# Setup phase reworked: layer norm applied after the weight product, staged support splitting shared by Vector and GpSimd, unreversed block order, loads moved to the Scalar queue

A Trainium2 kernel in raw Bass, reviewed for correctness before it was run.

## The reference

~~~python
import numpy as np
import jax
import jax.numpy as jnp
def _softmax(x, axis=-1):
    return jax.nn.softmax(x, axis=axis)
def _gelu(x):
    return jax.nn.gelu(x, approximate=True)
def _silu(x):
    return jax.nn.silu(x)
def _sigmoid(x):
    return jax.nn.sigmoid(x)
def _layernorm(x, axis=-1, eps=1e-5):
    m = jnp.mean(x, axis=axis, keepdims=True)
    v = jnp.var(x, axis=axis, keepdims=True)
    return (x - m) / jnp.sqrt(v + eps)
def _scatter_add(tgt, idx, src, axis=0):
    return tgt.at[idx].add(src)
def _segment_sum(src, seg, n):
    return jax.ops.segment_sum(src, seg, n)
kernel_name = 'mk_adj_preln_d1_adj_64_278616'
def setup_inputs(seed: int = 0):
    np.random.seed(seed)
    _w = jnp.asarray
    def _rec_inputs():
        import jax
        import jax.numpy as jnp
        _gk = jax.random.key(seed)
        x = -9.806e-05 + 1 * jax.random.normal(jax.random.fold_in(_gk, 1), (4096, 64), jnp.float32)
        _a = jax.random.bernoulli(jax.random.fold_in(_gk, 2), 0.000976562, (4096, 4096))
        _af = _a.astype(jnp.float32)
        adj = _af
        return x, adj
    x, adj = _rec_inputs()
    def _L0_gnn_setup():
        import jax, jax.numpy as jnp
        import numpy as np
        N, D_IN, D_OUT = (8192, 64, 64)
        MAX_NEIGH = 100
        DECAY = 0.5
        key = jax.random.key(seed)
        k1, k2, k3, k4 = jax.random.split(key, 4)
        stdv = 1.0 / np.sqrt(D_OUT)
        inputs = {'input': jax.random.normal(k1, (N, D_IN), dtype=jnp.float32), 'adj': jax.random.randint(k2, (N, N), 0, 2).astype(jnp.float32), 'weight': jax.random.uniform(k3, (D_IN, D_OUT), minval=-stdv, maxval=stdv, dtype=jnp.float32), 'bias': jax.random.uniform(k4, (D_OUT,), minval=-stdv, maxval=stdv, dtype=jnp.float32)}
        return inputs
    _L0_gnn_all = _L0_gnn_setup()
    _L0_gnn_in = {k: v for k, v in _L0_gnn_all.items() if k in ('weight', 'bias', )}
    del _L0_gnn_all
    return {
        "x": x,
        "adj": adj,
        "L0_gnn_weight": _L0_gnn_in["weight"],
        "L0_gnn_bias": _L0_gnn_in["bias"],
    }
def reference(x, adj, L0_gnn_weight, L0_gnn_bias):
    import jax
    import jax.numpy as jnp
    def _L0_gnn_ref(input, adj, weight, bias):
        import jax, jax.numpy as jnp
        import numpy as np
        N, D_IN, D_OUT = (8192, 64, 64)
        MAX_NEIGH = 100
        DECAY = 0.5
        support = input @ weight
        mask = (adj != 0).astype(support.dtype)
        rank = jnp.cumsum(mask, axis=1)
        deg = rank[:, -1:]
        k = jnp.minimum(deg, float(MAX_NEIGH))
        pos = rank - (deg - k)
        w = mask * jnp.where(pos > 0, DECAY ** (k - pos), 0.0)
        out = w @ support + bias
        return out
    h = jnp.maximum(_layernorm(x, axis=-1), 0.0)
    x = x + _L0_gnn_ref(h, adj, L0_gnn_weight, L0_gnn_bias)
    return x
_drawn_inputs = setup_inputs
def setup_inputs(seed=0):
    import zlib
    import numpy as np
    out = dict(_drawn_inputs(seed))
    spreads = {}
    factors = {}
    for name, (base, spread) in spreads.items():
        noise = np.random.default_rng([zlib.crc32(name.encode()), seed]).standard_normal(out[name].shape)
        drawn = base * np.exp(spread * noise) if base else spread * noise
        out[name] = jnp.asarray(drawn.astype(out[name].dtype))
    for name, factor in factors.items():
        out[name] = (out[name] * factor).astype(out[name].dtype)
    return out
~~~

## The kernel before

This version passed the check below.

~~~python
from contextlib import ExitStack
import concourse.bass as bass
from concourse import mybir
from concourse.alu_op_type import AluOpType as ALU
P = 128
MAX_NEIGH = 100
EPS = 1e-5
PARTS = 3
def decayed_neighbour_layer(nc, x, adj, weight, bias, out):
    F32, BF16, I16 = mybir.dt.float32, mybir.dt.bfloat16, mybir.dt.int16
    ACT = mybir.ActivationFunctionType
    X = mybir.AxisListType.X
    N, D = x.shape
    TILES = 8
    GROUPS = 2
    GT = TILES // GROUPS
    GR = GT * P
    ROWS = TILES * P
    SUPERS = N // ROWS
    BC = P - 1
    BLOCKS = N // BC
    TAIL = N - BLOCKS * BC
    CB = 2
    BUFS = 4
    CHUNKS = BLOCKS // CB
    CW = TAIL + CB * BC
    LB = BUFS * CB
    LOOPS = BLOCKS // LB
    ALL = BLOCKS + 1
    STEPS = GROUPS * ALL
    W3 = PARTS * D
    ONE = 1 << 7
    FULL = MAX_NEIGH * ONE
    SHIFT = 127 - MAX_NEIGH
    XT = N // P
    SETS = [(b, min(8, ALL - b)) for b in range(0, ALL, 8)]
    assert TAIL == 32 and BLOCKS % LB == 0
    ctx = ExitStack()
    with ctx:
        def sb(name, shape, dt):
            return ctx.enter_context(nc.sbuf_tensor(name, shape, dt))
        def sem(name):
            return ctx.enter_context(nc.semaphore(name))
        adj_sb = sb("adj_sb", [P, BUFS, TILES, CW], F32)
        mask_t = sb("mask_t", [P, 2, ROWS], BF16)
        mask_tail = sb("mask_tail", [P, ROWS], BF16)
        wts = sb("wts", [P, 2, ROWS], BF16)
        wts_tail = sb("wts_tail", [P, ROWS], BF16)
        sp = sb("sp", [P, ALL, W3], BF16)
        xs = sb("xs", [P, ALL, D], F32)
        xb = sb("xb", [P, XT * D], F32)
        xc = sb("xc", [P, ALL, D], F32)
        h = sb("h", [P, ALL, D], F32)
        h_t = sb("h_t", [D, ALL, P], F32)
        sup = sb("sup", [P, ALL, D], F32)
        red = sb("red", [P, TILES, D], F32)
        out_sb = sb("out_sb", [P, XT * D], F32)
        stat = sb("stat", [P, 8, ALL], F32)
        bias_sb = sb("bias_sb", [P, D], F32)
        w_sb = sb("w_sb", [D, D], F32)
        ident = sb("ident", [P, P], F32)
        ident_h = sb("ident_h", [P, P], BF16)
        cnt_w = sb("cnt_w", [P, P], BF16)
        cnt_tail = sb("cnt_tail", [P, P], BF16)
        tr_ps = [ctx.enter_context(nc.psum_tensor(f"tr_ps{g}", [P, 1024], BF16)) for g in range(GROUPS)]
        cnt_ps = ctx.enter_context(nc.psum_tensor("cnt_ps", [P, GROUPS, 512], F32))
        acc_ps = ctx.enter_context(nc.psum_tensor("acc_ps", [P, TILES // 2, 512], F32))
        x_zeroed = sem("x_zeroed")
        x_landed = sem("x_landed")
        x_tail_landed = sem("x_tail_landed")
        small_landed = sem("small_landed")
        adj_landed = [sem(f"adj_landed{i}") for i in range(BUFS)]
        out_landed = sem("out_landed")
        const_step = sem("const_step")
        const_ready = sem("const_ready")
        norm_step = sem("norm_step")
        norm_act = sem("norm_act")
        h_transposed = sem("h_transposed")
        ht_ready = sem("ht_ready")
        sup_product = sem("sup_product")
        hi_ready = sem("hi_ready")
        parts_step = sem("parts_step")
        tr_done = sem("tr_done")
        mask_ready = sem("mask_ready")
        carry_ready = sem("carry_ready")
        counted = sem("counted")
        wts_ready = sem("wts_ready")
        product_done = sem("product_done")
        acc_read = sem("acc_read")
        out_ready = sem("out_ready")
        block = ctx.enter_context(nc.Block())
        @block.sync
        def _(sp_):
            by_block = x[TAIL:N, :].rearrange("(b p) d -> p b d", p=BC)
            for p0, p1 in ((0, 112), (112, BC)):
                sp_.dma_start(xs[1 + p0:1 + p1, 0:BLOCKS], by_block[p0:p1]).then_inc(x_landed, 16)
            sp_.wait_ge(x_zeroed, 2)
            sp_.dma_start(xs[0:TAIL, BLOCKS], x[0:TAIL, :]).then_inc(x_tail_landed, 16)
            with sp_.Fori(0, SUPERS) as s:
                row0 = sp_.snap(s * ROWS)
                for c in range(CHUNKS):
                    if c == BUFS - 1:
                        free = STEPS
                    else:
                        free = (STEPS if c >= BUFS else 0) + GROUPS * CB * ((c - BUFS) % CHUNKS + 1)
                    sp_.wait_ge(tr_done, s * STEPS + free)
                    sp_.nop(nofuse=True)
                    hi = N - c * CB * BC
                    lo = 0 if c == CHUNKS - 1 else hi - CB * BC - 1
                    rows = adj[bass.ds(row0, ROWS), lo:hi]
                    sp_.dma_start(adj_sb[:, c % BUFS, :, CW - (hi - lo):CW], rows.rearrange("(t p) c -> p t c", p=P)
                                  ).then_inc(adj_landed[c % BUFS], 16)
            sp_.wait_ge(adj_landed[0], 16 * SUPERS * CHUNKS // BUFS)
            sp_.sem_inc(adj_landed[0], 16)
        @block.gpsimd
        def _(pool):
            pool.memset(xs[:, BLOCKS], 0.0).then_inc(x_zeroed, 1)
            pool.memset(xs[0:1, 0:BLOCKS], 0.0).then_inc(x_zeroed, 1)
            pool.dma_start(w_sb[:], weight).then_inc(small_landed, 16)
            pool.dma_start(bias_sb[:], bias.rearrange("(a d) -> a d", a=1).broadcast_to([P, D])).then_inc(small_landed, 16)
            pool.dma_start(xb[:].rearrange("p (t d) -> p t d", d=D), x.rearrange("(t p) d -> p t d", p=P)
                           ).then_inc(small_landed, 16)
            steps = [0]
            def const(instruction):
                instruction.then_inc(const_step, 1)
                steps[0] += 1
                pool.wait_ge(const_step, steps[0])
            def diagonal(tile, op, fill, base=0):
                n = tile.shape[1]
                const(pool.affine_select(out=tile, in_=tile, compare_op=op, fill=fill, base=base,
                                         pattern=[[-1, n]], channel_multiplier=1))
            const(pool.memset(ident[:], 0.0))
            diagonal(ident[:], ALU.not_equal, 1.0)
            const(pool.memset(ident_h[:], 0.0))
            diagonal(ident_h[:], ALU.not_equal, 1.0)
            const(pool.memset(cnt_w[:], -float(ONE)))
            diagonal(cnt_w[:], ALU.is_gt, 0.0)
            diagonal(cnt_w[:], ALU.not_equal, float(FULL))
            const(pool.memset(cnt_w[0:1, :], -1.0))
            const(pool.memset(cnt_w[:, 0:1], float(ONE)))
            const(pool.memset(cnt_w[0:1, 0:1], 1.0))
            const(pool.memset(cnt_tail[:], -float(ONE)))
            diagonal(cnt_tail[:], ALU.is_gt, 0.0)
            diagonal(cnt_tail[:], ALU.not_equal, float(FULL))
            const(pool.memset(cnt_tail[TAIL:TAIL + 1, :], -1.0))
            const(pool.memset(cnt_tail[:, TAIL:P], 0.0))
            const(pool.memset(mask_tail[:], 0.0))
            pool.sem_inc(const_ready, 1)
            with pool.Fori(0, SUPERS) as s:
                row0, col0 = pool.snap(s * ROWS), pool.snap(s * (TILES * D))
                pool.wait_ge(out_ready, s + 2)
                pool.nop(nofuse=True)
                pool.dma_start(out[bass.ds(row0, ROWS), :].rearrange("(t p) d -> p t d", p=P),
                               out_sb[:, bass.ds(col0, TILES * D)].rearrange("p (t d) -> p t d", d=D)
                               ).then_inc(out_landed, 16)
            pool.wait_ge(out_landed, 16 * SUPERS)
        @block.scalar
        def _(act):
            act.wait_ge(norm_step, 3)
            act.activation(h[:], xc[:], ACT.Square).then_inc(norm_act, 1)
            act.wait_ge(norm_step, 5)
            act.activation(stat[:, 3], stat[:, 2], ACT.Sqrt).then_inc(norm_act, 1)
            done = 0
            for e, (b0, nb) in enumerate(SETS):
                for b in range(b0, b0 + nb, 4):
                    n = min(4, b0 + nb - b)
                    done += 1
                    act.wait_ge(h_transposed, done)
                    act.activation(h_t[:, b:b + n], acc_ps[0:D, (b - b0) // 4, 0:n * P].rearrange("p (t r) -> p t r", r=P),
                                   ACT.Relu).then_inc(ht_ready, 1)
                act.wait_ge(sup_product, e + 1)
                act.activation(sp[:, b0:b0 + nb, 0:D], acc_ps[:, 2 + e % 2, 0:nb * D].rearrange("p (b d) -> p b d", d=D),
                               ACT.Copy, scale=float(2 ** SHIFT)).then_inc(hi_ready, 1)
            with act.Fori(0, SUPERS) as s:
                def encode(n, t, dst):
                    for g in range(GROUPS):
                        act.wait_ge(counted, s * STEPS + n * GROUPS + g + 1)
                        cols = slice(g * GR, (g + 1) * GR)
                        act.activation(dst[:, cols].bitcast(I16), cnt_ps[0:dst.shape[0], g], ACT.Relu
                                       ).then_inc(wts_ready, 1)
                with act.Fori(0, LOOPS) as q:
                    for t in range(LB):
                        encode(q * LB + t, t, wts[:, t % 2])
                encode(BLOCKS, 0, wts_tail[:])
        @block.vector
        def _(dve):
            dve.sem_inc(mask_ready, GROUPS)
            dve.sem_inc(acc_read, TILES // 2)
            dve.sem_inc(out_ready, 1)
            def group(tile, g):
                return tile[:, g * GR:(g + 1) * GR]
            def masks(base, n, t, g):
                dve.wait_ge(tr_done, base + (STEPS + n * GROUPS + g + 1))
                dst, rows = (mask_tail, TAIL) if t is None else (mask_t[:, t % 2], P)
                dve.tensor_scalar(dst[0:rows, g * GR:(g + 1) * GR], tr_ps[g][0:rows, 0:GR], 0.0, None, ALU.not_equal
                                  ).then_inc(mask_ready, 1)
            def carry(base, n, t, g, tail=False):
                dve.wait_ge(mask_ready, base + ((n + 2) * GROUPS + g + 1))
                dve.wait_ge(wts_ready, base + (n * GROUPS + g + 1))
                dst = mask_tail[TAIL:TAIL + 1] if tail else mask_t[0:1, (t + 1) % 2]
                dve.tensor_scalar(dst[:, g * GR:(g + 1) * GR], wts[0:1, t % 2, g * GR:(g + 1) * GR].bitcast(I16),
                                  float(FULL), None, ALU.min).then_inc(carry_ready, 1)
            def no_carry(g):
                dve.memset(mask_t[0:1, 0, g * GR:(g + 1) * GR], 0.0).then_inc(carry_ready, 1)
            dve.wait_ge(x_landed, 32)
            dve.wait_ge(x_tail_landed, 16)
            dve.tensor_reduce(stat[:, 0], xs[:], X, ALU.add).then_inc(norm_step, 1)
            dve.wait_ge(norm_step, 1)
            dve.tensor_scalar(stat[:, 1], stat[:, 0], 1.0 / D, None, ALU.mult).then_inc(norm_step, 1)
            dve.wait_ge(norm_step, 2)
            dve.tensor_tensor(xc[:], xs[:], per_row(stat[:, 1], D), ALU.subtract).then_inc(norm_step, 1)
            dve.wait_ge(norm_act, 1)
            dve.tensor_reduce(stat[:, 0], h[:], X, ALU.add).then_inc(norm_step, 1)
            dve.wait_ge(norm_step, 4)
            dve.tensor_scalar(stat[:, 2], stat[:, 0], 1.0 / D, EPS, ALU.mult, ALU.add).then_inc(norm_step, 1)
            dve.wait_ge(norm_act, 2)
            dve.reciprocal(stat[:, 4], stat[:, 3]).then_inc(norm_step, 1)
            dve.wait_ge(norm_step, 6)
            dve.tensor_tensor(stat[:, 5], stat[:, 4], stat[:, 4], ALU.mult).then_inc(norm_step, 1)
            dve.wait_ge(norm_step, 7)
            dve.tensor_tensor(stat[:, 6], stat[:, 5], stat[:, 2], ALU.mult).then_inc(norm_step, 1)
            dve.wait_ge(norm_step, 8)
            dve.tensor_scalar(stat[:, 5], stat[:, 6], -0.5, 1.5, ALU.mult, ALU.add).then_inc(norm_step, 1)
            dve.wait_ge(norm_step, 9)
            dve.tensor_tensor(stat[:, 7], stat[:, 5], stat[:, 4], ALU.mult).then_inc(norm_step, 1)
            dve.wait_ge(norm_step, 10)
            dve.tensor_tensor(h[:], xc[:], per_row(stat[:, 7], D), ALU.mult).then_inc(norm_step, 1)
            for e, (b0, nb) in enumerate(SETS):
                blk = slice(b0, b0 + nb)
                dve.wait_ge(hi_ready, e + 1)
                dve.tensor_scalar(sup[:, blk], acc_ps[:, 2 + e % 2, 0:nb * D].rearrange("p (b d) -> p b d", d=D),
                                  float(2 ** SHIFT), None, ALU.mult).then_inc(parts_step, 1)
                dve.wait_ge(parts_step, 4 * e + 1)
                dve.tensor_tensor(sup[:, blk], sup[:, blk], sp[:, blk, 0:D], ALU.subtract).then_inc(parts_step, 1)
                dve.wait_ge(parts_step, 4 * e + 2)
                dve.tensor_copy(sp[:, blk, D:2 * D], sup[:, blk]).then_inc(parts_step, 1)
                dve.wait_ge(parts_step, 4 * e + 3)
                dve.tensor_tensor(sp[:, blk, 2 * D:W3], sup[:, blk], sp[:, blk, D:2 * D], ALU.subtract
                                  ).then_inc(parts_step, 1)
            dve.wait_ge(const_ready, 1)
            for t in range(2):
                for g in range(GROUPS):
                    masks(0, t, t, g)
            for g in range(GROUPS):
                dve.wait_ge(mask_ready, GROUPS + g + 1)
                no_carry(g)
            dve.wait_ge(small_landed, 48)
            x3 = xb[:].rearrange("p (t d) -> p t d", d=D)
            dve.tensor_tensor(x3, x3, bias_sb[:].unsqueeze(1).broadcast_to([P, XT, D]), ALU.add).then_inc(norm_step, 1)
            with dve.Fori(0, SUPERS) as s:
                base = s * STEPS
                with dve.Fori(0, LOOPS - 1) as q:
                    inner = base + q * (LB * GROUPS)
                    for t in range(LB):
                        for g in range(GROUPS):
                            carry(inner, t, t, g)
                            masks(inner, t + 2, t, g)
                for t in range(LB):
                    n = BLOCKS - LB + t
                    for g in range(GROUPS):
                        carry(base, n, t, g, tail=t == LB - 1)
                        if t < LB - 2:
                            masks(base, n + 2, t, g)
                        elif t == LB - 2:
                            masks(base, BLOCKS, None, g)
                        else:
                            masks(base, ALL, 0, g)
                for g in range(GROUPS):
                    dve.wait_ge(mask_ready, base + (STEPS + GROUPS + g + 1))
                    no_carry(g)
                for g in range(GROUPS):
                    masks(base, ALL + 1, 1, g)
                cols = bass.ds(dve.snap(s * (TILES * D)), TILES * D)
                dve.wait_ge(product_done, s + 1)
                dve.wait_ge(out_ready, s + 1)
                for a in range(TILES // 2):
                    dve.tensor_reduce(red[:, 2 * a:2 * a + 2],
                                      acc_ps[:, a, 0:2 * W3].rearrange("p (t k d) -> p t d k", t=2, d=D),
                                      X, ALU.add).then_inc(acc_read, 1)
                dve.wait_ge(acc_read, s * (TILES // 2) + TILES)
                dve.tensor_tensor(out_sb[:, cols], red[:].rearrange("p t d -> p (t d)"), xb[:, cols], ALU.add
                                  ).then_inc(out_ready, 1)
        @block.tensor
        def _(pe):
            pe.sem_inc(tr_done, STEPS)
            pe.wait_ge(norm_step, 11)
            pe.wait_ge(const_ready, 1)
            pe.wait_ge(small_landed, 48)
            evacuated = 0
            for e, (b0, nb) in enumerate(SETS):
                if e:
                    pe.wait_ge(ht_ready, evacuated)
                for b in range(b0, b0 + nb, 4):
                    n = min(4, b0 + nb - b)
                    for t in range(n):
                        src = h[:, BLOCKS - 1 - (b + t) if b + t < BLOCKS else BLOCKS]
                        last = pe.transpose(acc_ps[0:D, (b - b0) // 4, t * P:(t + 1) * P], src, ident[:])
                    last.then_inc(h_transposed, 1)
                    evacuated += 1
                pe.wait_ge(ht_ready, evacuated)
                if e >= 2:
                    pe.wait_ge(hi_ready, e - 1)
                    pe.wait_ge(parts_step, 4 * (e - 2) + 1)
                for t in range(nb):
                    last = pe.matmul(acc_ps[:, 2 + e % 2, t * D:(t + 1) * D], h_t[:, b0 + t], w_sb[:],
                                     start=True, stop=True)
                last.then_inc(sup_product, 1)
            def transpose(base, landed, n, t, g):
                if t is not None and t % CB == 0 and g == 0:
                    pe.wait_ge(adj_landed[t // CB], landed)
                pe.wait_ge(mask_ready, base + (n * GROUPS + g + 1))
                if t is None:
                    buf, col = BUFS - 1, 0
                else:
                    buf, col = t // CB, TAIL - 1 + (CB - 1 - t % CB) * BC
                for i in range(GT):
                    words = adj_sb[:, buf, g * GT + i, col:col + P].bitcast(BF16).rearrange("p (c h) -> p c h", h=2)
                    last = pe.transpose(tr_ps[g][:, i * P:(i + 1) * P], words[:, :, 1], ident_h[:])
                last.then_inc(tr_done, 1)
            def count(base, n, t, g):
                pe.wait_ge(carry_ready, base + (n * GROUPS + g + 1))
                if t is None:
                    mm = pe.matmul(cnt_ps[:, g], cnt_tail[:], mask_tail[:, g * GR:(g + 1) * GR],
                                   start=True, stop=True)
                else:
                    mm = pe.matmul(cnt_ps[:, g], cnt_w[:], mask_t[:, t % 2, g * GR:(g + 1) * GR],
                                   start=True, stop=True)
                mm.then_inc(counted, 1)
            def product(o, t, g, first=False):
                for i in range(g * GT, (g + 1) * GT):
                    if t is None:
                        lhs, rhs = wts_tail[:, i * P:(i + 1) * P], sp[:, o]
                    else:
                        lhs, rhs = wts[:, t % 2, i * P:(i + 1) * P], sp[:, o]
                    last = pe.matmul(acc_ps[:, i // 2, (i % 2) * W3:(i % 2 + 1) * W3], lhs, rhs,
                                     start=first and i % 2 == 0, stop=True, skip_group_check=True)
                return last
            for t in range(2):
                for g in range(GROUPS):
                    transpose(0, 16, t, t, g)
            pe.wait_ge(parts_step, 4 * len(SETS))
            with pe.Fori(0, SUPERS) as s:
                base = s * STEPS
                lands = s * (16 * CHUNKS // BUFS)
                for t in range(LB):
                    if t == 1:
                        pe.wait_ge(acc_read, s * (TILES // 2) + TILES // 2)
                    for g in range(GROUPS):
                        count(base, t, t, g)
                        if t:
                            product(t - 1, t - 1, g, first=t == 1)
                        transpose(base, lands + (16 if t + 2 < LB else 32), t + 2, (t + 2) % LB, g)
                with pe.Fori(1, LOOPS - 1) as q:
                    inner = base + q * (LB * GROUPS)
                    for t in range(LB):
                        for g in range(GROUPS):
                            count(inner, t, t, g)
                            product(q * LB + (t - 1), t - 1, g)
                            transpose(inner, lands + q * 16 + (16 if t + 2 < LB else 32), t + 2, (t + 2) % LB, g)
                for t in range(LB):
                    n = BLOCKS - LB + t
                    for g in range(GROUPS):
                        count(base, n, t, g)
                        product(n - 1, t - 1, g)
                        if t < LB - 2:
                            transpose(base, lands + 16 * LOOPS, n + 2, t + 2, g)
                        elif t == LB - 2:
                            transpose(base, None, BLOCKS, None, g)
                        else:
                            transpose(base, lands + 16 * (LOOPS + 1), ALL, 0, g)
                for g in range(GROUPS):
                    count(base, BLOCKS, None, g)
                    product(BLOCKS - 1, LB - 1, g)
                    transpose(base, None, ALL + 1, 1, g)
                for g in range(GROUPS):
                    pe.wait_ge(wts_ready, base + (STEPS - GROUPS + g + 1))
                    last = product(BLOCKS, None, g)
                last.then_inc(product_done, 1)
def per_row(ap, n):
    return ap.unsqueeze(2).broadcast_to([ap.shape[0], ap.shape[1], n])
_INS = ["x", "adj", "L0_gnn_weight", "L0_gnn_bias"]
def kernel(**inputs):
    import numpy as np
    import concourse.bacc as bacc
    from concourse.bass_utils import run_bass_kernel_spmd as run
    nc = bacc.Bacc("TRN2", target_bir_lowering=False, num_devices=1)
    arrays, args = {}, []
    for name in _INS:
        a = np.ascontiguousarray(inputs[name])
        arrays[f"in_{name}"] = a
        args.append(nc.dram_tensor(f"in_{name}", a.shape, mybir.dt.from_np(a.dtype), kind="ExternalInput").ap())
    args.append(nc.dram_tensor("out_x", inputs["x"].shape, mybir.dt.float32, kind="ExternalOutput").ap())
    decayed_neighbour_layer(nc, *args)
    return run(nc, [arrays], core_ids=[0]).results[0]["out_x"]
~~~

## The change

The change shortens the time before the main adjacency loop starts. Transposes and the weight product run on the centred rows, and the positive row factor 1/std (with the 2^27 scale) is multiplied in afterwards, so TensorE can run while the variance is still being computed. Support blocks are produced in the order the main loop consumes them. VectorE splits the first eight into three bf16 parts, GpSimd splits the rest behind the running loop, and TensorE waits for each set only when it needs it.

~~~diff
--- before.py
+++ after.py
@@ -32,9 +32,10 @@
     ONE = 1 << 7
     FULL = MAX_NEIGH * ONE
     SHIFT = 127 - MAX_NEIGH
     XT = N // P
-    SETS = [(b, min(8, ALL - b)) for b in range(0, ALL, 8)]
+    SETS = [(b, LB) for b in range(BLOCKS - LB, -1, -LB)] + [(BLOCKS, 1)]
+    HALVES = [(b, LB // 2) for b in range(BLOCKS - LB // 2, -1, -LB // 2)] + [(BLOCKS, 1)]
     assert TAIL == 32 and BLOCKS % LB == 0
     ctx = ExitStack()
     with ctx:
         def sb(name, shape, dt):
@@ -49,9 +50,9 @@
         sp = sb("sp", [P, ALL, W3], BF16)
         xs = sb("xs", [P, ALL, D], F32)
         xb = sb("xb", [P, XT * D], F32)
         xc = sb("xc", [P, ALL, D], F32)
-        h = sb("h", [P, ALL, D], F32)
+        sq = sb("sq", [P, ALL, D], F32)
         h_t = sb("h_t", [D, ALL, P], F32)
         sup = sb("sup", [P, ALL, D], F32)
         red = sb("red", [P, TILES, D], F32)
         out_sb = sb("out_sb", [P, XT * D], F32)
@@ -71,16 +72,20 @@
         small_landed = sem("small_landed")
         adj_landed = [sem(f"adj_landed{i}") for i in range(BUFS)]
         out_landed = sem("out_landed")
         const_step = sem("const_step")
+        ident_ready = sem("ident_ready")
         const_ready = sem("const_ready")
+        w_landed = sem("w_landed")
         norm_step = sem("norm_step")
-        norm_act = sem("norm_act")
-        h_transposed = sem("h_transposed")
+        root_ready = sem("root_ready")
+        xc_transposed = sem("xc_transposed")
         ht_ready = sem("ht_ready")
         sup_product = sem("sup_product")
-        hi_ready = sem("hi_ready")
-        parts_step = sem("parts_step")
+        sup_ready = sem("sup_ready")
+        split_step = [sem("split_step0"), sem("split_step1")]
+        first_parts_ready = sem("first_parts_ready")
+        more_parts_ready = sem("more_parts_ready")
         tr_done = sem("tr_done")
         mask_ready = sem("mask_ready")
         carry_ready = sem("carry_ready")
         counted = sem("counted")
@@ -88,8 +93,21 @@
         product_done = sem("product_done")
         acc_read = sem("acc_read")
         out_ready = sem("out_ready")
         block = ctx.enter_context(nc.Block())
+        def split(eng, who, e, k):
+            step = split_step[who]
+            blk = slice(SETS[e][0], sum(SETS[e]))
+            eng.wait_ge(sup_ready, e + 1)
+            eng.tensor_tensor(sup[:, blk], sup[:, blk], per_row(stat[:, 7, blk], D), ALU.mult).then_inc(step, 1)
+            eng.wait_ge(step, 4 * k + 1)
+            eng.tensor_copy(sp[:, blk, 0:D], sup[:, blk]).then_inc(step, 1)
+            eng.wait_ge(step, 4 * k + 2)
+            eng.tensor_tensor(sup[:, blk], sup[:, blk], sp[:, blk, 0:D], ALU.subtract).then_inc(step, 1)
+            eng.wait_ge(step, 4 * k + 3)
+            eng.tensor_copy(sp[:, blk, D:2 * D], sup[:, blk]).then_inc(step, 1)
+            eng.wait_ge(step, 4 * k + 4)
+            return eng.tensor_tensor(sp[:, blk, 2 * D:W3], sup[:, blk], sp[:, blk, D:2 * D], ALU.subtract)
         @block.sync
         def _(sp_):
             by_block = x[TAIL:N, :].rearrange("(b p) d -> p b d", p=BC)
             for p0, p1 in ((0, 112), (112, BC)):
@@ -115,12 +133,8 @@
         @block.gpsimd
         def _(pool):
             pool.memset(xs[:, BLOCKS], 0.0).then_inc(x_zeroed, 1)
             pool.memset(xs[0:1, 0:BLOCKS], 0.0).then_inc(x_zeroed, 1)
-            pool.dma_start(w_sb[:], weight).then_inc(small_landed, 16)
-            pool.dma_start(bias_sb[:], bias.rearrange("(a d) -> a d", a=1).broadcast_to([P, D])).then_inc(small_landed, 16)
-            pool.dma_start(xb[:].rearrange("p (t d) -> p t d", d=D), x.rearrange("(t p) d -> p t d", p=P)
-                           ).then_inc(small_landed, 16)
             steps = [0]
             def const(instruction):
                 instruction.then_inc(const_step, 1)
                 steps[0] += 1
@@ -130,8 +144,9 @@
                 const(pool.affine_select(out=tile, in_=tile, compare_op=op, fill=fill, base=base,
                                          pattern=[[-1, n]], channel_multiplier=1))
             const(pool.memset(ident[:], 0.0))
             diagonal(ident[:], ALU.not_equal, 1.0)
+            pool.sem_inc(ident_ready, 1)
             const(pool.memset(ident_h[:], 0.0))
             diagonal(ident_h[:], ALU.not_equal, 1.0)
             const(pool.memset(cnt_w[:], -float(ONE)))
             diagonal(cnt_w[:], ALU.is_gt, 0.0)
@@ -145,8 +160,11 @@
             const(pool.memset(cnt_tail[TAIL:TAIL + 1, :], -1.0))
             const(pool.memset(cnt_tail[:, TAIL:P], 0.0))
             const(pool.memset(mask_tail[:], 0.0))
             pool.sem_inc(const_ready, 1)
+            pool.wait_ge(norm_step, 11)
+            for e in range(1, len(SETS)):
+                split(pool, 1, e, e - 1).then_inc(more_parts_ready, 1)
             with pool.Fori(0, SUPERS) as s:
                 row0, col0 = pool.snap(s * ROWS), pool.snap(s * (TILES * D))
                 pool.wait_ge(out_ready, s + 2)
                 pool.nop(nofuse=True)
@@ -155,23 +173,27 @@
                                ).then_inc(out_landed, 16)
             pool.wait_ge(out_landed, 16 * SUPERS)
         @block.scalar
         def _(act):
-            act.wait_ge(norm_step, 3)
-            act.activation(h[:], xc[:], ACT.Square).then_inc(norm_act, 1)
-            act.wait_ge(norm_step, 5)
-            act.activation(stat[:, 3], stat[:, 2], ACT.Sqrt).then_inc(norm_act, 1)
-            done = 0
-            for e, (b0, nb) in enumerate(SETS):
-                for b in range(b0, b0 + nb, 4):
-                    n = min(4, b0 + nb - b)
-                    done += 1
-                    act.wait_ge(h_transposed, done)
-                    act.activation(h_t[:, b:b + n], acc_ps[0:D, (b - b0) // 4, 0:n * P].rearrange("p (t r) -> p t r", r=P),
-                                   ACT.Relu).then_inc(ht_ready, 1)
+            act.dma_start(w_sb[:], weight).then_inc(w_landed, 16)
+            act.dma_start(bias_sb[:], bias.rearrange("(a d) -> a d", a=1).broadcast_to([P, D])).then_inc(small_landed, 16)
+            act.dma_start(xb[:].rearrange("p (t d) -> p t d", d=D), x.rearrange("(t p) d -> p t d", p=P)
+                          ).then_inc(small_landed, 16)
+            def bring(e):
+                b0, nb = SETS[e]
                 act.wait_ge(sup_product, e + 1)
-                act.activation(sp[:, b0:b0 + nb, 0:D], acc_ps[:, 2 + e % 2, 0:nb * D].rearrange("p (b d) -> p b d", d=D),
-                               ACT.Copy, scale=float(2 ** SHIFT)).then_inc(hi_ready, 1)
+                act.copy(sup[:, b0:b0 + nb], acc_ps[:, e % 4, 0:nb * D].rearrange("p (b d) -> p b d", d=D)
+                         ).then_inc(sup_ready, 1)
+            for i, (b, n) in enumerate(HALVES):
+                act.wait_ge(xc_transposed, i + 1)
+                act.activation(h_t[:, b:b + n], cnt_ps[0:D, i % 2, 0:n * P].rearrange("p (t r) -> p t r", r=P),
+                               ACT.Relu).then_inc(ht_ready, 1)
+                if i >= 2 and i % 2 == 0:
+                    bring(i // 2 - 1)
+                if i == 5:
+                    act.wait_ge(norm_step, 6)
+                    act.activation(stat[:, 3], stat[:, 2], ACT.Sqrt).then_inc(root_ready, 1)
+            bring(len(SETS) - 1)
             with act.Fori(0, SUPERS) as s:
                 def encode(n, t, dst):
                     for g in range(GROUPS):
                         act.wait_ge(counted, s * STEPS + n * GROUPS + g + 1)
@@ -208,44 +230,35 @@
             dve.wait_ge(norm_step, 1)
             dve.tensor_scalar(stat[:, 1], stat[:, 0], 1.0 / D, None, ALU.mult).then_inc(norm_step, 1)
             dve.wait_ge(norm_step, 2)
             dve.tensor_tensor(xc[:], xs[:], per_row(stat[:, 1], D), ALU.subtract).then_inc(norm_step, 1)
-            dve.wait_ge(norm_act, 1)
-            dve.tensor_reduce(stat[:, 0], h[:], X, ALU.add).then_inc(norm_step, 1)
+            dve.wait_ge(norm_step, 3)
+            dve.tensor_tensor(sq[:], xc[:], xc[:], ALU.mult).then_inc(norm_step, 1)
             dve.wait_ge(norm_step, 4)
+            dve.tensor_reduce(stat[:, 0], sq[:], X, ALU.add).then_inc(norm_step, 1)
+            dve.wait_ge(norm_step, 5)
             dve.tensor_scalar(stat[:, 2], stat[:, 0], 1.0 / D, EPS, ALU.mult, ALU.add).then_inc(norm_step, 1)
-            dve.wait_ge(norm_act, 2)
+            dve.wait_ge(root_ready, 1)
             dve.reciprocal(stat[:, 4], stat[:, 3]).then_inc(norm_step, 1)
-            dve.wait_ge(norm_step, 6)
+            dve.wait_ge(norm_step, 7)
             dve.tensor_tensor(stat[:, 5], stat[:, 4], stat[:, 4], ALU.mult).then_inc(norm_step, 1)
-            dve.wait_ge(norm_step, 7)
+            dve.wait_ge(norm_step, 8)
             dve.tensor_tensor(stat[:, 6], stat[:, 5], stat[:, 2], ALU.mult).then_inc(norm_step, 1)
-            dve.wait_ge(norm_step, 8)
-            dve.tensor_scalar(stat[:, 5], stat[:, 6], -0.5, 1.5, ALU.mult, ALU.add).then_inc(norm_step, 1)
             dve.wait_ge(norm_step, 9)
+            dve.tensor_scalar(stat[:, 5], stat[:, 6], -0.5 * 2 ** SHIFT, 1.5 * 2 ** SHIFT, ALU.mult, ALU.add
+                              ).then_inc(norm_step, 1)
+            dve.wait_ge(norm_step, 10)
             dve.tensor_tensor(stat[:, 7], stat[:, 5], stat[:, 4], ALU.mult).then_inc(norm_step, 1)
-            dve.wait_ge(norm_step, 10)
-            dve.tensor_tensor(h[:], xc[:], per_row(stat[:, 7], D), ALU.mult).then_inc(norm_step, 1)
-            for e, (b0, nb) in enumerate(SETS):
-                blk = slice(b0, b0 + nb)
-                dve.wait_ge(hi_ready, e + 1)
-                dve.tensor_scalar(sup[:, blk], acc_ps[:, 2 + e % 2, 0:nb * D].rearrange("p (b d) -> p b d", d=D),
-                                  float(2 ** SHIFT), None, ALU.mult).then_inc(parts_step, 1)
-                dve.wait_ge(parts_step, 4 * e + 1)
-                dve.tensor_tensor(sup[:, blk], sup[:, blk], sp[:, blk, 0:D], ALU.subtract).then_inc(parts_step, 1)
-                dve.wait_ge(parts_step, 4 * e + 2)
-                dve.tensor_copy(sp[:, blk, D:2 * D], sup[:, blk]).then_inc(parts_step, 1)
-                dve.wait_ge(parts_step, 4 * e + 3)
-                dve.tensor_tensor(sp[:, blk, 2 * D:W3], sup[:, blk], sp[:, blk, D:2 * D], ALU.subtract
-                                  ).then_inc(parts_step, 1)
+            dve.wait_ge(norm_step, 11)
+            split(dve, 0, 0, 0).then_inc(first_parts_ready, 1)
             dve.wait_ge(const_ready, 1)
             for t in range(2):
                 for g in range(GROUPS):
                     masks(0, t, t, g)
             for g in range(GROUPS):
                 dve.wait_ge(mask_ready, GROUPS + g + 1)
                 no_carry(g)
-            dve.wait_ge(small_landed, 48)
+            dve.wait_ge(small_landed, 32)
             x3 = xb[:].rearrange("p (t d) -> p t d", d=D)
             dve.tensor_tensor(x3, x3, bias_sb[:].unsqueeze(1).broadcast_to([P, XT, D]), ALU.add).then_inc(norm_step, 1)
             with dve.Fori(0, SUPERS) as s:
                 base = s * STEPS
@@ -282,30 +295,30 @@
                                   ).then_inc(out_ready, 1)
         @block.tensor
         def _(pe):
             pe.sem_inc(tr_done, STEPS)
-            pe.wait_ge(norm_step, 11)
-            pe.wait_ge(const_ready, 1)
-            pe.wait_ge(small_landed, 48)
-            evacuated = 0
-            for e, (b0, nb) in enumerate(SETS):
-                if e:
-                    pe.wait_ge(ht_ready, evacuated)
-                for b in range(b0, b0 + nb, 4):
-                    n = min(4, b0 + nb - b)
+            pe.wait_ge(norm_step, 3)
+            pe.wait_ge(ident_ready, 1)
+            pe.wait_ge(w_landed, 16)
+            for i in range(len(HALVES) + 1):
+                if i < len(HALVES):
+                    if i >= 2:
+                        pe.wait_ge(ht_ready, i - 1)
+                    b, n = HALVES[i]
                     for t in range(n):
-                        src = h[:, BLOCKS - 1 - (b + t) if b + t < BLOCKS else BLOCKS]
-                        last = pe.transpose(acc_ps[0:D, (b - b0) // 4, t * P:(t + 1) * P], src, ident[:])
-                    last.then_inc(h_transposed, 1)
-                    evacuated += 1
-                pe.wait_ge(ht_ready, evacuated)
-                if e >= 2:
-                    pe.wait_ge(hi_ready, e - 1)
-                    pe.wait_ge(parts_step, 4 * (e - 2) + 1)
-                for t in range(nb):
-                    last = pe.matmul(acc_ps[:, 2 + e % 2, t * D:(t + 1) * D], h_t[:, b0 + t], w_sb[:],
-                                     start=True, stop=True)
-                last.then_inc(sup_product, 1)
+                        last = pe.transpose(cnt_ps[0:D, i % 2, t * P:(t + 1) * P], xc[:, b + t], ident[:])
+                    last.then_inc(xc_transposed, 1)
+                if i:
+                    b, n = HALVES[i - 1]
+                    e, b0 = (i - 1) // 2, SETS[(i - 1) // 2][0]
+                    pe.wait_ge(ht_ready, i)
+                    if e >= 4:
+                        pe.wait_ge(sup_ready, e - 3)
+                    for t in range(b, b + n):
+                        last = pe.matmul(acc_ps[:, e % 4, (t - b0) * D:(t - b0 + 1) * D], h_t[:, t], w_sb[:],
+                                         start=True, stop=True)
+                    if b == b0:
+                        last.then_inc(sup_product, 1)
             def transpose(base, landed, n, t, g):
                 if t is not None and t % CB == 0 and g == 0:
                     pe.wait_ge(adj_landed[t // CB], landed)
                 pe.wait_ge(mask_ready, base + (n * GROUPS + g + 1))
@@ -325,21 +338,23 @@
                 else:
                     mm = pe.matmul(cnt_ps[:, g], cnt_w[:], mask_t[:, t % 2, g * GR:(g + 1) * GR],
                                    start=True, stop=True)
                 mm.then_inc(counted, 1)
-            def product(o, t, g, first=False):
+            def product(b, t, g, first=False):
                 for i in range(g * GT, (g + 1) * GT):
                     if t is None:
-                        lhs, rhs = wts_tail[:, i * P:(i + 1) * P], sp[:, o]
+                        lhs, rhs = wts_tail[:, i * P:(i + 1) * P], sp[:, b]
                     else:
-                        lhs, rhs = wts[:, t % 2, i * P:(i + 1) * P], sp[:, o]
+                        lhs, rhs = wts[:, t % 2, i * P:(i + 1) * P], sp[:, b]
                     last = pe.matmul(acc_ps[:, i // 2, (i % 2) * W3:(i % 2 + 1) * W3], lhs, rhs,
                                      start=first and i % 2 == 0, stop=True, skip_group_check=True)
                 return last
+            pe.wait_ge(const_ready, 1)
             for t in range(2):
                 for g in range(GROUPS):
                     transpose(0, 16, t, t, g)
-            pe.wait_ge(parts_step, 4 * len(SETS))
+            pe.wait_ge(first_parts_ready, 1)
+            pe.wait_ge(sup_ready, len(SETS))
             with pe.Fori(0, SUPERS) as s:
                 base = s * STEPS
                 lands = s * (16 * CHUNKS // BUFS)
                 for t in range(LB):
@@ -347,31 +362,35 @@
                         pe.wait_ge(acc_read, s * (TILES // 2) + TILES // 2)
                     for g in range(GROUPS):
                         count(base, t, t, g)
                         if t:
-                            product(t - 1, t - 1, g, first=t == 1)
+                            product(BLOCKS - t, t - 1, g, first=t == 1)
                         transpose(base, lands + (16 if t + 2 < LB else 32), t + 2, (t + 2) % LB, g)
                 with pe.Fori(1, LOOPS - 1) as q:
                     inner = base + q * (LB * GROUPS)
                     for t in range(LB):
+                        if t == 1:
+                            pe.wait_ge(more_parts_ready, q)
                         for g in range(GROUPS):
                             count(inner, t, t, g)
-                            product(q * LB + (t - 1), t - 1, g)
+                            product((BLOCKS - t) - q * LB, t - 1, g)
                             transpose(inner, lands + q * 16 + (16 if t + 2 < LB else 32), t + 2, (t + 2) % LB, g)
                 for t in range(LB):
                     n = BLOCKS - LB + t
+                    if t == 1:
+                        pe.wait_ge(more_parts_ready, len(SETS) - 1)
                     for g in range(GROUPS):
                         count(base, n, t, g)
-                        product(n - 1, t - 1, g)
+                        product(BLOCKS - n, t - 1, g)
                         if t < LB - 2:
                             transpose(base, lands + 16 * LOOPS, n + 2, t + 2, g)
                         elif t == LB - 2:
                             transpose(base, None, BLOCKS, None, g)
                         else:
                             transpose(base, lands + 16 * (LOOPS + 1), ALL, 0, g)
                 for g in range(GROUPS):
                     count(base, BLOCKS, None, g)
-                    product(BLOCKS - 1, LB - 1, g)
+                    product(0, LB - 1, g)
                     transpose(base, None, ALL + 1, 1, g)
                 for g in range(GROUPS):
                     pe.wait_ge(wts_ready, base + (STEPS - GROUPS + g + 1))
                     last = product(BLOCKS, None, g)
~~~

## The check

The check is the build for the chip, then a run in the instruction-level simulator with its race detector on. The run must end, and the outputs must be finite and agree with the reference within bounds. The ways it can end:

A. it passes
B. a data race: two accesses to the same memory (SBUF, PSUM or DRAM) that nothing orders, a PSUM bank conflict among them
C. a semaphore race: a wait that different increments can meet, or an increment or clear that is not ordered with a wait and can change what the wait sees
D. deadlock or hang: instructions wait on each other for ever, whether the build finds the cycle, the simulator stops, or the run times out
E. NaN or inf turns up in an output or on the way
F. wrong values: finite, but they differ from the reference by more than the check allows
G. a read of memory that was never written or still holds another tile's data, or an access out of bounds
H. the build refuses the kernel: no space, an operand or instruction that the hardware rules do not allow, or a check of the builder such as low-precision accumulation
I. the chip stops the program with an error

## The review, before the run

**Block order.** The old `sp[:, o]` held x block 31−o; the new `sp[:, b]` holds block b.
- With BLOCKS=32, LB=8 and LOOPS=4, the old o = t−1, q·8+t−1, n−1 and 31 become 32−t, 32−t−8q, 32−n and 0. These match the four edited `product` calls, and the tail stays 32.
- `SETS` is (24,8),(16,8),(8,8),(0,8),(32,1). `HALVES` is 28,24,…,0 by fours, then (32,1), nine in all.

**`sp` readiness.** In the first eight steps `product` reads b=31..25, all in set 0, behind `first_parts_ready`.
- In `Fori(1, LOOPS - 1)`, q is 1 and 2. At t=0, b is 24 and then 16, from sets already waited for.
- At t=1, b is 23 and then 15, the first blocks of sets 1 and 2, behind `pe.wait_ge(more_parts_ready, q)`.
- The last section starts with b=8 from set 2. It waits for 4 before b=7, which covers set 3 and the tail.
- The semaphore never falls, so later `s` trips pass.

**`cnt_ps` as transpose space.** PE writes bank i%2 after `ht_ready >= i-1`, so half i−2 has been evacuated.
- A half uses 4·128 = 512 fp32, exactly one bank.
- The last PE trip (i=9) waits for `ht_ready` 9, so no Relu still reads these banks when `count` first writes them.

**`acc_ps` as product space.** A set uses 8·64 = 512 columns of bank e%4.
- `sup_product` rises only on the second half of a set (`b == b0`), after PE has issued both halves in order.
- Set 4 reuses bank 0 after `sup_ready >= 1`. The main products start after `pe.wait_ge(sup_ready, len(SETS))`, so all five ScalarE copies are done.

**Deadlock.** ScalarE calls `bring(0)` at i=2, after Relu 2. PE then needs only `ht_ready` 2 to finish set 0.
- The same holds at i=4, 6 and 8. `bring(4)` needs `ht_ready` 9, which was already given.
- The Sqrt at i=5 waits for `norm_step` 6, which VectorE reaches alone.
- VectorE needs `root_ready` and then `sup_ready` 1; neither depends on its masks.
- GpSimd needs `norm_step` 11 and `sup_ready`. No cycle.

**`norm_step` counts.** 3 is `xc`, 4 is `sq`, 5 the second reduce, 6 the variance, 7 the reciprocal, 8–10 the Newton terms and 11 `stat[:, 7]`. Every wait names the right one. The second write of `stat[:, 5]` follows a wait for its reader (9).

**`split`.** Four increments per call match `4 * k + 1` to `4 * k + 4`, with k=0 on VectorE and k=e−1 on GpSimd.
- Each engine has its own step semaphore, and every dependent pair has a wait. The Trainium skill's GPSIMD page says consecutive Pool instructions do not order the eight cores, though here each core rereads only its own 16 partitions.
- The unwaited last operation touches a different `blk` from the next call. GpSimd reads only SBUF, because ScalarE moved the product out of PSUM first.

**Loads and constants.** `w_sb` has its own semaphore. The two remaining loads total 32, which VectorE waits for in full. `ident` is covered by `ident_ready`; `ident_h`, `cnt_w` and `mask_tail` by `const_ready`, now waited for before the adjacency transposes.

**Numerics.** The row factor is positive, so Relu commutes with it. Output partition p of block t is row p, which matches `stat[:, 7, blk]`.
- Zero rows have variance EPS, so the factor is about 316·2^27 = 4.2e10, times an exact 0. This stays finite.
- The three-part split still captures the residuals.

**Space.** `sq` replaces `h` at the same size, and PSUM stays at eight banks.

**Least trusted place.** `product((BLOCKS - t) - q * LB, t - 1, g)` subtracts a loop value from an integer and uses it as a dynamic index, a form the old kernel never used. Its range is 9..24, inside 33. The remaining doubt is whether the builder accepts that expression, along with mixed fp32/bf16 `tensor_tensor` on GpSimd.

Chances: A 0.87, B 0.03, C 0.02, D 0.02, E 0.005, F 0.015, G 0.01, H 0.025, I 0.005.

Forecast: A

## The result

The version passed the check.

## An earlier try

An earlier version of this change gave wrong values:

~~~text
output 0 (4096, 64): relative error 4.907e-02 (under 2e-2 is asked for); farthest at (934, 1): 1.8560000658035278 for 1.0734922885894775
~~~

From that version to this one:

~~~diff
--- before.py
+++ after.py
@@ -33,8 +33,8 @@
     FULL = MAX_NEIGH * ONE
     SHIFT = 127 - MAX_NEIGH
     XT = N // P
-    SETS = [(b, min(8, ALL - b)) for b in range(0, ALL, 8)]
-    HALVES = [(b, min(4, ALL - b)) for b in range(0, ALL, 4)]
+    SETS = [(b, LB) for b in range(BLOCKS - LB, -1, -LB)] + [(BLOCKS, 1)]
+    HALVES = [(b, LB // 2) for b in range(BLOCKS - LB // 2, -1, -LB // 2)] + [(BLOCKS, 1)]
     assert TAIL == 32 and BLOCKS % LB == 0
     ctx = ExitStack()
     with ctx:
@@ -73,7 +73,9 @@
         adj_landed = [sem(f"adj_landed{i}") for i in range(BUFS)]
         out_landed = sem("out_landed")
         const_step = sem("const_step")
+        ident_ready = sem("ident_ready")
         const_ready = sem("const_ready")
+        w_landed = sem("w_landed")
         norm_step = sem("norm_step")
         root_ready = sem("root_ready")
         xc_transposed = sem("xc_transposed")
@@ -132,10 +134,6 @@
         def _(pool):
             pool.memset(xs[:, BLOCKS], 0.0).then_inc(x_zeroed, 1)
             pool.memset(xs[0:1, 0:BLOCKS], 0.0).then_inc(x_zeroed, 1)
-            pool.dma_start(w_sb[:], weight).then_inc(small_landed, 16)
-            pool.dma_start(bias_sb[:], bias.rearrange("(a d) -> a d", a=1).broadcast_to([P, D])).then_inc(small_landed, 16)
-            pool.dma_start(xb[:].rearrange("p (t d) -> p t d", d=D), x.rearrange("(t p) d -> p t d", p=P)
-                           ).then_inc(small_landed, 16)
             steps = [0]
             def const(instruction):
                 instruction.then_inc(const_step, 1)
@@ -147,6 +145,7 @@
                                          pattern=[[-1, n]], channel_multiplier=1))
             const(pool.memset(ident[:], 0.0))
             diagonal(ident[:], ALU.not_equal, 1.0)
+            pool.sem_inc(ident_ready, 1)
             const(pool.memset(ident_h[:], 0.0))
             diagonal(ident_h[:], ALU.not_equal, 1.0)
             const(pool.memset(cnt_w[:], -float(ONE)))
@@ -175,6 +174,10 @@
             pool.wait_ge(out_landed, 16 * SUPERS)
         @block.scalar
         def _(act):
+            act.dma_start(w_sb[:], weight).then_inc(w_landed, 16)
+            act.dma_start(bias_sb[:], bias.rearrange("(a d) -> a d", a=1).broadcast_to([P, D])).then_inc(small_landed, 16)
+            act.dma_start(xb[:].rearrange("p (t d) -> p t d", d=D), x.rearrange("(t p) d -> p t d", p=P)
+                          ).then_inc(small_landed, 16)
             def bring(e):
                 b0, nb = SETS[e]
                 act.wait_ge(sup_product, e + 1)
@@ -254,7 +257,7 @@
             for g in range(GROUPS):
                 dve.wait_ge(mask_ready, GROUPS + g + 1)
                 no_carry(g)
-            dve.wait_ge(small_landed, 48)
+            dve.wait_ge(small_landed, 32)
             x3 = xb[:].rearrange("p (t d) -> p t d", d=D)
             dve.tensor_tensor(x3, x3, bias_sb[:].unsqueeze(1).broadcast_to([P, XT, D]), ALU.add).then_inc(norm_step, 1)
             with dve.Fori(0, SUPERS) as s:
@@ -294,16 +297,15 @@
         def _(pe):
             pe.sem_inc(tr_done, STEPS)
             pe.wait_ge(norm_step, 3)
-            pe.wait_ge(const_ready, 1)
-            pe.wait_ge(small_landed, 48)
+            pe.wait_ge(ident_ready, 1)
+            pe.wait_ge(w_landed, 16)
             for i in range(len(HALVES) + 1):
                 if i < len(HALVES):
                     if i >= 2:
                         pe.wait_ge(ht_ready, i - 1)
                     b, n = HALVES[i]
                     for t in range(n):
-                        src = xc[:, BLOCKS - 1 - (b + t) if b + t < BLOCKS else BLOCKS]
-                        last = pe.transpose(cnt_ps[0:D, i % 2, t * P:(t + 1) * P], src, ident[:])
+                        last = pe.transpose(cnt_ps[0:D, i % 2, t * P:(t + 1) * P], xc[:, b + t], ident[:])
                     last.then_inc(xc_transposed, 1)
                 if i:
                     b, n = HALVES[i - 1]
@@ -314,7 +316,7 @@
                     for t in range(b, b + n):
                         last = pe.matmul(acc_ps[:, e % 4, (t - b0) * D:(t - b0 + 1) * D], h_t[:, t], w_sb[:],
                                          start=True, stop=True)
-                    if b + n == sum(SETS[e]):
+                    if b == b0:
                         last.then_inc(sup_product, 1)
             def transpose(base, landed, n, t, g):
                 if t is not None and t % CB == 0 and g == 0:
@@ -337,15 +339,16 @@
                     mm = pe.matmul(cnt_ps[:, g], cnt_w[:], mask_t[:, t % 2, g * GR:(g + 1) * GR],
                                    start=True, stop=True)
                 mm.then_inc(counted, 1)
-            def product(o, t, g, first=False):
+            def product(b, t, g, first=False):
                 for i in range(g * GT, (g + 1) * GT):
                     if t is None:
-                        lhs, rhs = wts_tail[:, i * P:(i + 1) * P], sp[:, o]
+                        lhs, rhs = wts_tail[:, i * P:(i + 1) * P], sp[:, b]
                     else:
-                        lhs, rhs = wts[:, t % 2, i * P:(i + 1) * P], sp[:, o]
+                        lhs, rhs = wts[:, t % 2, i * P:(i + 1) * P], sp[:, b]
                     last = pe.matmul(acc_ps[:, i // 2, (i % 2) * W3:(i % 2 + 1) * W3], lhs, rhs,
                                      start=first and i % 2 == 0, stop=True, skip_group_check=True)
                 return last
+            pe.wait_ge(const_ready, 1)
             for t in range(2):
                 for g in range(GROUPS):
                     transpose(0, 16, t, t, g)
@@ -360,7 +363,7 @@
                     for g in range(GROUPS):
                         count(base, t, t, g)
                         if t:
-                            product(t - 1, t - 1, g, first=t == 1)
+                            product(BLOCKS - t, t - 1, g, first=t == 1)
                         transpose(base, lands + (16 if t + 2 < LB else 32), t + 2, (t + 2) % LB, g)
                 with pe.Fori(1, LOOPS - 1) as q:
                     inner = base + q * (LB * GROUPS)
@@ -369,7 +372,7 @@
                             pe.wait_ge(more_parts_ready, q)
                         for g in range(GROUPS):
                             count(inner, t, t, g)
-                            product(q * LB + (t - 1), t - 1, g)
+                            product((BLOCKS - t) - q * LB, t - 1, g)
                             transpose(inner, lands + q * 16 + (16 if t + 2 < LB else 32), t + 2, (t + 2) % LB, g)
                 for t in range(LB):
                     n = BLOCKS - LB + t
@@ -377,7 +380,7 @@
                         pe.wait_ge(more_parts_ready, len(SETS) - 1)
                     for g in range(GROUPS):
                         count(base, n, t, g)
-                        product(n - 1, t - 1, g)
+                        product(BLOCKS - n, t - 1, g)
                         if t < LB - 2:
                             transpose(base, lands + 16 * LOOPS, n + 2, t + 2, g)
                         elif t == LB - 2:
@@ -386,7 +389,7 @@
                             transpose(base, lands + 16 * (LOOPS + 1), ALL, 0, g)
                 for g in range(GROUPS):
                     count(base, BLOCKS, None, g)
-                    product(BLOCKS - 1, LB - 1, g)
+                    product(0, LB - 1, g)
                     transpose(base, None, ALL + 1, 1, g)
                 for g in range(GROUPS):
                     pe.wait_ge(wts_ready, base + (STEPS - GROUPS + g + 1))
~~~

## Why

**Row factor against row.** This change moves the layer norm's 1/std from before the transposes to after the weight product. `split` multiplies `sup[:, blk]` by `per_row(stat[:, 7, blk], D)`, so position b of `sup` must hold x block b.

- In the new code it does. The transpose reads `xc[:, b + t]`, Relu writes `h_t[:, b:b + n]`, and the product reads `h_t[:, t]` into `(t - b0) * D`. `bring` then copies to `sup[:, b0:b0 + nb]`.
- The earlier try transposed `BLOCKS - 1 - (b + t)`, while `split` and `stat` do not change between the versions. Position b held x block 31−b and was scaled by block b's factor. Since 31−b never equals b, all 32 blocks other than the tail got another block's factor.
- The base kernel had the same reversal without harm, because `h` was already scaled before it was reversed.
- Rows of 64 standard normals have similar deviations, so the result was a modest error: `relative error 4.907e-02 (under 2e-2 is asked for)`.
- Partition 0 is zero in every block 0..31, so the large factor there still met exact zeros.

Other edits came in the same step: loads moved to ScalarE, plus `ident_ready` and `w_landed`. No run separates them. They move waits and queues but not values, and the earlier try already waited for all constants and loads before its first transpose.

**Consumer order.** With the reversal gone, the main loop must count down. Step n needs block 31−n.
- The four calls give 32−t, `(BLOCKS - t) - q * LB`, `BLOCKS - n` and 0, each paired with the weights of the step before.
- One `product` left with its old index would pair weights with the wrong rows (not run).

**Set order.** `SETS` starts at block 24, so the set that VectorE splits first covers the first eight steps.
- `pe.wait_ge(more_parts_ready, q)` at t=1 comes just before b=23 and b=15, the first blocks of sets 1 and 2. The last section waits for 4 before b=7.
- Ascending sets would have left block 31 to GpSimd, while the one wait on split parts that TensorE makes before the first eight products is `first_parts_ready` (not run).

**Signal on the right half.** Within a set the halves now descend, so the last is the one with `b == b0`. The earlier condition `b + n == sum(SETS[e])` would fire after the first half, and ScalarE could copy columns the second half had yet to write (not run).

**PSUM reuse.** The transposes use bank i%2 of `cnt_ps` after `pe.wait_ge(ht_ready, i - 1)`. Half i−2 has then been evacuated, and ScalarE reads the other bank.
- The products use bank e%4 of `acc_ps`. Only set 4 reuses one, after `sup_ready` 1.
- `pe.wait_ge(sup_ready, len(SETS))` holds the main accumulation back until all five copies are out.

**Split steps.** `split_step` is one semaphore per engine, with four increments per call matched by `4 * k + 1` to `4 * k + 4`. Had VectorE and GpSimd shared one semaphore, either engine's increments could meet the other's waits (not run).

**Scale.** 2^27 is folded into the Newton constants as `-0.5 * 2 ** SHIFT` and `1.5 * 2 ** SHIFT`. It is a power of two, so it adds no rounding of its own, and the row factor is positive, so Relu and the product before scaling are equivalent up to rounding.

The evidence does not show the size of the final error, the time gained, or which waits have slack.

## On a chip

A simulator pass leaves open how GpSimd's `split` runs beside VectorE's work on a chip: the Trainium skill's GPSIMD page says the two share SBUF interfaces and contend when a VectorE instruction has two SBUF inputs or runs in a 2-port perf mode. The bias add into `x3` has two SBUF inputs, while the masks read PSUM, so the bias add and a GpSimd step may block one another and `more_parts_ready` may come late, which costs time and not values. No chip run is shown, so accuracy and timing there rest on nothing shown.

## The review in hindsight

The forecast was right. The deciding steps were tracing the four `product` indices against the new block order and noting that the output row "matches `stat[:, 7, blk]`".

One real weakness is where the doubt was placed. The review named `product((BLOCKS - t) - q * LB, t - 1, g)` as least trusted and worried whether the builder takes the expression. The earlier try shows that the delicate place was the alignment of the late row factor with the block order, which got one sentence under numerics.

That sentence mainly settles the partition. The block position needs the chain `xc[:, b + t]`, `h_t[:, b:b + n]`, `sup[:, b0:b0 + nb]`, `stat[:, 7, blk]` written out. The review saw that the old `sp[:, o]` held block 31−o, but did not say that keeping this reversal would now have been wrong.

The range 9..24 it gave for the dynamic index is correct, and the build accepted the expression.

## What to carry to other kernels

When a per-row scale moves from before a permutation to after it, follow the block index through every buffer and check that the scale is indexed in the same order. A reversal that was harmless on data already scaled gives a wrong factor if the scale is not reversed with it. When similar rows are swapped, the error can be finite and only a few percent, as in the earlier try here. When the order of production is turned round, recheck each "last piece" condition and each consumer index with real numbers.
